# A change to a kernel

A Trainium2 kernel in Tile for eight cores. Each change is traced through the code before it is run; then its result is given, and at the end why.

## The inputs

From the reference program:

~~~python
kernel_name = 'mk_conv_attn_hybrid_d2_conv_nhwc128_90e233'
def setup_float32(seed: int = 0):
    np.random.seed(seed)
    _w = jnp.asarray
    def _rec_inputs():
        import jax
        import jax.numpy as jnp
        _gk = jax.random.key(0)
        x = -0.0005207 + 1.001 * jax.random.normal(jax.random.fold_in(_gk, 1), (4, 32, 128, 128), jnp.float32)
        return x
    x = _rec_inputs()
    def _L0_conv_setup():
        import jax, jax.numpy as jnp
        import numpy as np
        R = 2
        key = jax.random.key(0)
        k1, k2 = jax.random.split(key)
        x = jax.random.normal(k1, (4, 32, 128, 128), dtype=jnp.float32)
        gamma = jax.random.normal(k2, (1,), dtype=jnp.float32)
        return {'x': x, 'gamma': gamma}
    _L0_conv_all = _L0_conv_setup()
    _L0_conv_in = {k: v for k, v in _L0_conv_all.items() if k in ('gamma', )}
    del _L0_conv_all
    def _L1_attn_setup():
        import jax, jax.numpy as jnp
        import numpy as np
        B, N, D = (8, 8192, 128)
        H, KQ = (8, 64)
        key = jax.random.key(0)
        k1, k2, k3, k4 = jax.random.split(key, 4)
        std = 0.02
        x = jax.random.normal(k1, (B, N, D), dtype=jnp.float32)
        Wk = jax.random.normal(k2, (H, KQ, D), dtype=jnp.float32) * std
        Wq = jax.random.normal(k3, (H, KQ, D), dtype=jnp.float32) * std
        Wv = jax.random.normal(k4, (H, D, D), dtype=jnp.float32) * std
        return {'x': x, 'Wk': Wk, 'Wq': Wq, 'Wv': Wv}
    _L1_attn_all = _L1_attn_setup()
    _L1_attn_in = {k: v for k, v in _L1_attn_all.items() if k in ('Wk', 'Wq', 'Wv', )}
    del _L1_attn_all
    def _L1_ffn_setup():
        import jax, jax.numpy as jnp
        import numpy as np
        B, N, D, C, E, K = (8, 8192, 128, 128, 8, 2)
        key = jax.random.key(0)
        k0, k1, k2 = jax.random.split(key, 3)
        x = jax.random.normal(k0, (B, N, D), dtype=jnp.float32)
        router_w = jax.random.normal(k1, (D, E), dtype=jnp.float32) * 0.05
        router_b = jnp.zeros((E,), dtype=jnp.float32)
        expert_w = jax.random.normal(k2, (E, D, C), dtype=jnp.float32) * (1.0 / np.sqrt(D))
        expert_b = jnp.zeros((E, C), dtype=jnp.float32)
        return {'x': x, 'router_w': router_w, 'router_b': router_b, 'expert_w': expert_w, 'expert_b': expert_b}
    _L1_ffn_all = _L1_ffn_setup()
    _L1_ffn_in = {k: v for k, v in _L1_ffn_all.items() if k in ('router_w', 'router_b', 'expert_w', 'expert_b', )}
    del _L1_ffn_all
    return {
        "x": x,
        "L0_conv_gamma": _L0_conv_in["gamma"],
        "L1_attn_Wk": _L1_attn_in["Wk"],
        "L1_attn_Wq": _L1_attn_in["Wq"],
        "L1_attn_Wv": _L1_attn_in["Wv"],
        "L1_ffn_router_w": _L1_ffn_in["router_w"],
        "L1_ffn_router_b": _L1_ffn_in["router_b"],
        "L1_ffn_expert_w": _L1_ffn_in["expert_w"],
        "L1_ffn_expert_b": _L1_ffn_in["expert_b"],
    }
def setup_inputs():
    return {k: jnp.asarray(v).astype(jnp.bfloat16) for k, v in setup_float32(0).items()}
~~~

## The kernel

This version passes the check below. Parts that the changes do not touch are left out, as marked.

~~~python
from concourse import mybir, bass
from concourse.masks import make_identity
from concourse.replica_groups import get_cc_xor_peer_info
ACT = mybir.ActivationFunctionType
ALU = mybir.AluOpType
AX = mybir.AxisListType
ET = mybir.EngineType
f32 = mybir.dt.float32
bf16 = mybir.dt.bfloat16
N_ARMS = 512
CHUNKS = [(0, 4), (4, 3), (7, 3), (10, 2), (12, 2), (14, 2)]
def input_shard_spec():
    return {"x": (("core_a", "core_b"), None, "hbm", None)}
def peer(arm, xor):
    return get_cc_xor_peer_info(arm.logical, xor, node_id_4=arm.node_id_4)
def kernel(tc, ins, outs):
    nc = tc.nc
    out = outs[0]
    x = ins["x"]
    with (
        tc.manual_schedule(engines={ET.PE, ET.Activation, ET.DVE, ET.SP, ET.Pool}),
        tc.sbuf_pool(name="sb", bufs=1) as sb,
        tc.sbuf_pool(name="wk", bufs=4) as wk,
    ):
        T = sb.tile([128, 16, 128], bf16, name="T")
# ... lines 26 to 30 left out
        gam = sb.tile([128, 1], bf16, name="gam")
        wq = sb.tile([128, 4, 128], bf16, name="wq")
        wk_ = sb.tile([128, 4, 128], bf16, name="wk_")
        wv = sb.tile([128, 8, 128], bf16, name="wv")
        we = sb.tile([128, 8, 128], bf16, name="we")
        wr = sb.tile([128, 8], bf16, name="wr")
        rb = sb.tile([128, 8], bf16, name="rb")
        kb = sb.tile([32, 4, 128], bf16, name="kb")
        xres = sb.tile([128, 2, 8, 128], bf16, name="xres")
        ident = sb.tile([128, 128], bf16, name="ident")
        make_identity(nc, ident[:])
        nc.gpsimd.memset(kb[:], 0.0)
        qT = sb.tile([128, 16, 130], bf16, name="qT")
        qTp = sb.tile([128, 16, 130], bf16, name="qTp")
        qn = sb.tile([128, 16, 128], bf16, name="qn")
        qnp = sb.tile([128, 16, 128], bf16, name="qnp")
        nc.gpsimd.memset(qT[:, :, 128:130], 1.0)
        onesb = sb.tile([128, 1], bf16, name="onesb")
        nc.vector.memset(onesb[:], 1.0)
        mone = sb.tile([128, 1], f32, name="mone")
        nc.vector.memset(mone[:], -1.0)
        epsc = sb.tile([128, 1], f32, name="epsc")
        nc.vector.memset(epsc[:], 1e-5)
        cmat = sb.tile([128, 128], bf16, name="cmat")
        gamf = sb.tile([128, 1], f32, name="gamf")
        idg = sb.tile([128, 128], bf16, name="idg")
        rbf = sb.tile([128, 8], f32, name="rbf")
        def late_loads():
            nc.sync.dma_start(out=gam[:], in_=ins["L0_conv_gamma"][:].unsqueeze(0).broadcast_to([128, 1]))
            nc.sync.dma_start(out=wq[:], in_=ins["L1_attn_Wq"][:].rearrange("(j a) k d -> (a k) j d", a=2))
            nc.sync.dma_start(out=wk_[:], in_=ins["L1_attn_Wk"][:].rearrange("(j a) k d -> (a k) j d", a=2))
            nc.sync.dma_start(out=wv[:], in_=ins["L1_attn_Wv"][:].rearrange("h e d -> e h d"))
            nc.sync.dma_start(out=we[:], in_=ins["L1_ffn_expert_w"][:].rearrange("e d c -> d e c"))
            nc.sync.dma_start(out=wr[:], in_=ins["L1_ffn_router_w"][:, :])
            nc.sync.dma_start(out=rb[:], in_=ins["L1_ffn_router_b"][:].unsqueeze(0).broadcast_to([128, 8]))
            for k in range(4):
                nc.sync.dma_start(out=kb[k * 8:(k + 1) * 8, k, :], in_=ins["L1_ffn_expert_b"][:, :])
            xr = x[0].rearrange("c (e f h r) w -> e f r c h w", e=2, f=2, r=2)
            for e in range(2):
                for f in range(2):
                    for r in range(2):
                        p0 = f * 64 + r * 32
                        nc.sync.dma_start(out=xres[p0:p0 + 32, e], in_=xr[e, f, r])
        Mpeer = sb.tile([128, 128], bf16, name="Mpeer")
        every = sb.tile([128, 8, 16, 128], bf16, name="every")
        Mb = sb.tile([128, 128], bf16, name="Mb")
        T1p = sb.tile([128, 8, 4, 256], bf16, name="T1p")
        mine = sb.tile([128, 16, 128], bf16, name="mine")
        x1 = sb.tile([128, 2, 8, 128], bf16, name="x1")
        x1s = sb.tile([128, 2, 8, 128], bf16, name="x1s")
        x1sT = sb.tile([128, 2048], bf16, name="x1sT")
        idv = ident[:].rearrange("p (f r c) -> p f r c", f=2, r=2)
        def tokcols(t, e, h):
            return t.rearrange("p (h r e f c) -> p h e f r c", h=2, r=2, e=2, f=2, c=32)[:, h, e]
        with tc.collective(
            replica_groups=[list(range(8))],
            shared_outs=[qnp[:], qTp[:], Mpeer[:], T1p[:], every[:]],
            sems=5 + len(CHUNKS),
        ) as cc:
            st = sb.tile([128, 6, 16], f32, name="st")
            mv = sb.tile([128, 16], f32, name="mv")
            dm = sb.tile([128, 16], f32, name="dm")
            rstd = sb.tile([128, 16], f32, name="rstd")
            def gv(t, A, h):
                if A == 0:
                    return t.rearrange("p (e a g) -> p a e g", e=2, a=2)[:, 0]
                return t.rearrange("p (e a q h) -> p a h e q", e=2, a=2, q=2)[:, 1, h]
            def slots(A, h, xp):
                r = []
                for q in range(2):
                    for e in range(2):
                        for g in ((0, 1) if A == 0 else (h,)):
                            src = None
                            if xp is not None:
                                src = xp[q][:, e, g, :] if A == 0 else xp[h, q][:, e, :]
                            r.append((e, 4 * A + 2 * q + g, src))
                return r
            def ln_stats(A, h, xp):
                for e, s, src in slots(A, h, xp):
                    if src is None:
                        src = x1[:, e, s, :]
                    nc.vector.bn_stats(st[:, :, e * 8 + s], src)
            def ln_agg(A, h):
                mvv, dmv = gv(mv[:], A, h), gv(dm[:], A, h)
                nc.vector.tensor_tensor(dmv, gv(st[:, 1], A, h), gv(st[:, 4], A, h), ALU.subtract)
                nc.vector.tensor_tensor(mvv, gv(st[:, 2], A, h), gv(st[:, 5], A, h), ALU.add)
                nc.vector.tensor_tensor(dmv, dmv, dmv, ALU.mult)
                nc.vector.scalar_tensor_tensor(mvv, dmv, 32.0, mvv, ALU.mult, ALU.add)
            def ln_rstd(A, h):
                mvv = gv(mv[:], A, h)
                nc.scalar.activation(mvv, mvv, ACT.Ln, scale=1.0 / 128, bias=epsc[:])
                nc.scalar.activation(gv(rstd[:], A, h), mvv, ACT.Exp, scale=-0.5)
            def ln_apply(A, h, xp, n_act):
                sl = slots(A, h, xp)
                for i, (e, s, src) in enumerate(sl):
                    if src is None:
                        src = x1[:, e, s, :]
                    r = rstd[:, e * 8 + s:e * 8 + s + 1]
                    if i < len(sl) - n_act:
                        nc.vector.tensor_scalar(x1s[:, e, s, :], src, r, None, ALU.mult)
                    else:
                        nc.scalar.activation(x1s[:, e, s, :], src, ACT.Copy, scale=r)
            def xt_pe(A, tp, hs=(0, 1)):
                for h in hs:
                    for q in range(2):
                        for e in range(2):
                            nc.tensor.transpose(tokcols(tp[:, q * 512:(q + 1) * 512], e, h), x1s[:, e, 4 * A + 2 * q + h, :], ident[:])
# ... lines 138 to 141 left out
            ):
                pS_ctx = tc.psum_pool(name="pS", bufs=2)
                pS = pS_ctx.__enter__()
                def bank(name, dt=f32):
                    return pa.tile([128, 512 if dt == f32 else 1024], dt, name=name, tag="a")
                Tv = T[:].rearrange("p (q h r) (w s) -> p q r s h w", q=4, h=2, r=2, s=2)
                d2 = sb.tile([128, 16], f32, name="d2")
                ri = sb.tile([128, 16], f32, name="ri")
                qs = sa.tile([128, 16, 128], bf16, name="qs")
                tps, tns = {}, {}
                def pos_pe(q):
                    tp = bank(f"tp{q}", bf16)
                    for rr in range(4):
                        for h in range(2):
                            nc.tensor.transpose(tp[h * 64:(h + 1) * 64, rr * 128:(rr + 1) * 128],
                                                Tv[:, q, rr % 2, rr // 2, h], ident[:])
                    tps[q] = tp
                def pos_evac(q):
                    nc.vector.tensor_copy(qT[:, q * 4:q * 4 + 4, 0:128].rearrange("p b (r c) -> p b r c", r=4),
                                          tps[q][:, 0:512].rearrange("p (r b c) -> p b r c", r=4, b=4))
                def pos_sq(q, act):
                    for b in range(4):
                        t = q * 4 + b
                        jk = sp.tile([128, 128], bf16, name=f"jk{t}", tag="jk")
                        if b % 2 == 0 or not act:
                            nc.vector.tensor_tensor_reduce(out=jk[:], in0=qT[:, t, 0:128], in1=qT[:, t, 0:128], op0=ALU.mult,
                                                           op1=ALU.add, scale=1.0, scalar=0.0, accum_out=d2[:, t:t + 1])
                        else:
                            nc.scalar.activation(jk[:], qT[:, t, 0:128], ACT.Square, accum_out=d2[:, t:t + 1])
                def pos_ri(q):
                    g = slice(q * 4, q * 4 + 4)
                    nc.scalar.activation(ri[:, g], d2[:, g], ACT.Ln)
                    nc.scalar.activation(ri[:, g], ri[:, g], ACT.Exp, scale=-0.5)
                def pos_scale(q, act):
                    for b in range(4):
                        t = q * 4 + b
                        if b % 2 == 0 or not act:
                            nc.vector.tensor_scalar(qs[:, t, :], qT[:, t, 0:128], ri[:, t:t + 1], None, ALU.mult)
                        else:
                            nc.scalar.activation(qs[:, t, :], qT[:, t, 0:128], ACT.Copy, scale=ri[:, t:t + 1])
                def pos_tn(q):
                    tn = bank(f"tn{q}", bf16)
                    for b in range(4):
                        nc.tensor.transpose(tn[:, b * 128:(b + 1) * 128], qs[:, q * 4 + b, :], ident[:])
                    tns[q] = tn
                def pos_out(q, act=False):
                    dst = qn[:, q * 4:q * 4 + 4, :].rearrange("p a b -> p (a b)")
                    if act:
                        nc.scalar.copy(dst, tns[q][:, 0:512])
                    else:
                        nc.vector.tensor_copy(dst, tns[q][:, 0:512])
# ... lines 193 to 206 left out
                pos_evac(2)
                pos_evac(3)
                late_loads()
                own = list(range(16))
                halves = [[("o", t) for t in own] + [("p", t) for t in range(8, 16)] + [("p", t) for t in range(8)],
                          [("o", t) for t in range(8, 16)] + [("p", t) for t in range(8, 16)]]
                steps = [(A, k) for A in range(2) for k in halves[A]]
                Ss = {}
                qB = qn[:, 8:16, :].rearrange("p a (i x) -> p i a x", i=4)
                T1o = sa.tile([128, 8, 4, 256], bf16, name="T1o")
                T1x = sa.tile([128, 8, 4, 256], bf16, name="T1x")
                PBo = sa.tile([128, 8, 4, 256], bf16, name="PBo")
                PBp = sa.tile([128, 8, 4, 256], bf16, name="PBp")
                def score(i):
                    A, (src, t) = steps[i]
                    Sp = pS.tile([128, 1024], f32, name=f"S{i}", tag="S")
                    kt = qn[:, t, :] if src == "o" else qnp[:, t, :]
                    for j in range(2):
                        if A == 0:
                            rhs = qn[:, j * 4:j * 4 + 4, :].rearrange("p a b -> p (a b)")
                        else:
                            rhs = qB[:, 2 * j:2 * j + 2]
                        nc.tensor.matmul(Sp[:, j * 512:(j + 1) * 512], kt, rhs, start=True, stop=True)
                    Ss[i] = Sp
                def mirror(PT, src, a):
                    T1 = T1o if src == "o" else T1x
                    dst = T1[:].rearrange("p b j (a x) -> p a (b j) x", a=8)[:, a]
                    nc.vector.transpose(out=dst, in_=PT[:].rearrange("p (m y) -> p m y", y=32))
                def spread(T1, PB):
                    for i in range(4):
                        for j in range(4):
                            nc.sync.dma_start(out=PB[j * 32:(j + 1) * 32, :, i, :], in_=T1[i * 32:(i + 1) * 32, :, j, :])
                def exchange_p():
                    for arm in tc.SwitchCoreId([ET.Pool], n=N_ARMS):
                        p = peer(arm, 1)
                        cc.remote_dma(T1p[:], T1x[:], remote_sem=cc.sems[3], pid=p.peer_pid,
                                      routing_id=p.peer_routing_id, dma_engine_mask=p.peer_dma_mask)
                    cc.wait_inc(cc.sems[3], 16, acquire=[T1p[:]])
                    spread(T1p, PBp)
                def exchange():
                    for arm in tc.SwitchCoreId([ET.Pool], n=N_ARMS):
                        p = peer(arm, 1)
                        cc.remote_dma(qnp[:], qn[:], remote_sem=cc.sems[0], pid=p.peer_pid,
                                      routing_id=p.peer_routing_id, dma_engine_mask=p.peer_dma_mask)
                        cc.remote_dma(qTp[:], qT[:], remote_sem=cc.sems[1], pid=p.peer_pid,
                                      routing_id=p.peer_routing_id, dma_engine_mask=p.peer_dma_mask)
                    cc.wait_inc(cc.sems[0], 16, acquire=[qnp[:]])
                    cc.wait_inc(cc.sems[1], 16, acquire=[qTp[:]])
                Wd = {}
                def center(w, n):
                    s = sb.tile([128, n], f32, name=f"cs_{w.name}")
                    nc.vector.tensor_reduce(s[:], w[:], AX.X, ALU.add)
                    nc.vector.tensor_scalar(s[:], s[:], 1.0 / 128, None, ALU.mult)
                    o = sb.tile([128, n, 128], bf16, name=f"c_{w.name}")
                    nc.vector.tensor_tensor(o[:], w[:], s[:].unsqueeze(2).broadcast_to([128, n, 128]), ALU.subtract)
                    return o
                AT = sb.tile([128, 8, 128], bf16, name="AT")
                WvT = sb.tile([128, 1024], bf16, name="WvT")
                Wc = sb.tile([128, 1024], bf16, name="Wc")
                Rx = sb.tile([128, 9], bf16, name="Rx")
                def consts():
                    nc.vector.tensor_copy(gamf[:], gam[:])
                    nc.vector.tensor_copy(rbf[:], rb[:])
                    nc.vector.tensor_scalar(cmat[:], ident[:], -1.0 / 128, None, ALU.add)
                    nc.vector.tensor_scalar(idg[:], ident[:], gamf[:], None, ALU.mult)
                def w_center():
                    Wd["q"], Wd["k"], Wd["v"] = center(wq, 4), center(wk_, 4), center(wv, 8)
                def w_at(h2):
                    ps = bank(f"at{h2}")
                    for i in range(4):
                        pr = slice(64 * h2, 64 * h2 + 64)
                        nc.tensor.matmul(ps[:, i * 128:(i + 1) * 128], Wd["k"][pr, i, :], Wd["q"][pr, i, :], start=True, stop=True)
                    nc.vector.tensor_copy(AT[:, h2 * 4:h2 * 4 + 4, :].rearrange("p a b -> p (a b)"), ps[:])
                def w_vt():
                    ps = bank("wvt", bf16)
                    for h in range(8):
                        nc.tensor.transpose(ps[:, h * 128:(h + 1) * 128], Wd["v"][:, h, :], ident[:])
                    nc.vector.tensor_copy(WvT[:], ps[:])
                def w_c(j):
                    ps = bank(f"wc{j}")
                    nc.tensor.matmul(ps[:], cmat[:], we[:].rearrange("p e c -> p (e c)")[:, j * 512:(j + 1) * 512], start=True, stop=True)
                    nc.vector.tensor_copy(Wc[:, j * 512:(j + 1) * 512], ps[:])
                def w_r():
                    ps = bank("wr_")
                    nc.tensor.matmul(ps[:, 0:8], cmat[:], wr[:], start=True, stop=True)
                    nc.vector.tensor_copy(Rx[:, 0:8], ps[:, 0:8])
                    nc.vector.tensor_copy(Rx[:, 8:9], onesb[:])
                xqs = {}
                def post_scale(A, banks):
                    w = 3
                    if A not in xqs:
                        xqs[A] = (sb.tile([128, 8, 128], bf16, name=f"xq{A}"), sb.tile([128, 8], f32, name=f"rc{A}"))
                    xq, rc = xqs[A]
                    av = [a[:, 0:390].rearrange("p (a b) -> p a b", b=130) for a in accs[A]]
                    us = [(j, slice(w * j, min(w * j + w, 8)), min(w, 8 - w * j)) for j in banks]
                    for i in range(len(us) + 1):
                        if i < len(us):
                            j, u, n = us[i]
                            nc.vector.reciprocal(rc[:, u], av[j][:, 0:n, 128])
                        if i > 0:
                            j, u, n = us[i - 1]
                            nc.vector.tensor_tensor(xq[:, u, :], av[j][:, 0:n, 0:128],
                                                    rc[:, u].unsqueeze(2).broadcast_to([128, n, 128]), ALU.mult)
                def post_a(q):
                    t = bank(f"xpA{q}")
                    xp = t[:].rearrange("p (e h w) -> p e h w", e=2, h=2)
                    nc.tensor.matmul(xp, ident[:], xres[:, :, 2 * q:2 * q + 2, :], start=True, stop=False)
                    for hq in range(4):
                        f = hq % 2
                        for s_ in range(2):
                            o = xp[f * 64:f * 64 + 64, hq // 2].rearrange("p h (w s) -> p s (h w)", s=2)[:, s_]
                            nc.tensor.matmul(o, xqs[0][0][:, q * 4 + hq, s_ * 64:s_ * 64 + 64], idg[:],
                                             start=False, stop=(hq >= 2 and s_ == 1))
                    nc.vector.tensor_copy(x1[:, :, 2 * q:2 * q + 2, :], xp)
                def post_b_res(xp, h):
                    for q in range(2):
                        nc.tensor.matmul(xp[h, q], ident[:], xres[:, :, 4 + 2 * q + h, :], start=(h == 1 or q == 0), stop=False)
                def post_b(xp, i):
                    h, v = i // 2, i % 2
                    idx = idg[:].rearrange("p (e f x) -> p f e x", e=2, f=2)
                    for q in range(2):
                        for f in range(2):
                            for s_ in range(2):
                                o = xp[h, q][f * 64:f * 64 + 64].rearrange("p e (v x s) -> p v s e x", v=2, s=2)[:, v, s_]
                                nc.tensor.matmul(o, xqs[1][0][:, 2 * i + q, s_ * 64:s_ * 64 + 64], idx[:, f],
                                                 start=False, stop=(v == 1 and s_ == 1 and (q == 1 or h == 1)))
                fill = {
# ... lines 334 to 336 left out
                    3: [lambda: pos_tn(2), lambda: pos_out(2)],
                    4: [lambda: pos_tn(3), lambda: pos_out(3)],
                    5: [exchange],
                    18: [lambda: spread(T1o, PBo)],
                    24: [exchange_p, consts, w_center],
                    33: [lambda: w_c(0)], 34: [lambda: w_c(1)], 35: [w_r], 36: [lambda: w_at(0)], 37: [lambda: w_at(1)], 38: [w_vt],
                    40: [lambda: post_a(0)],
                    42: [lambda: post_a(1)],
                    43: [lambda: ln_stats(0, 0, None), lambda: ln_agg(0, 0)],
                    47: [lambda: ln_rstd(0, 0), lambda: ln_apply(0, 0, None, 0)],
                }
                accs = {}
                score(0)
                score(1)
                def av_mm(A, u, lhsT, V, first, last):
                    w = 3
                    nc.tensor.matmul(accs[A][u // w][:, (u % w) * 130:(u % w) * 130 + 129], lhsT, V,
                                     start=(first and u % w == 0), stop=(last and (u % w == w - 1 or u == 7)))
                def vals(src, t):
                    return qT[:, t, 0:129] if src == "o" else qTp[:, t, 0:129]
                for i, (A, (src, t)) in enumerate(steps):
                    first = i in (0, 32)
                    if first:
                        accs[A] = [bank(f"av{A}_{j}") for j in range(3)]
                    PT = sp.tile([128, 1024], bf16, name=f"PT{i}", tag="PT", bufs=6)
                    nc.scalar.activation(PT[:], Ss.pop(i)[:], ACT.Exp, bias=mone[:])
                    if A == 0 and t >= 8:
                        mirror(PT, src, t - 8)
                    for fn in fill.get(i, []):
                        fn()
                    if i + 2 < len(steps):
                        score(i + 2)
                    for u in range(8 if i < 47 else 0):
                        av_mm(A, u, PT[:, u * 128:(u + 1) * 128], vals(src, t), first, i == 31)
                    if i == 31:
                        post_scale(0, (0, 1, 2))
                def mirrored(us, srcs="op"):
                    for src in srcs:
                        PB = PBo if src == "o" else PBp
                        for t in range(8):
                            for u in us:
                                av_mm(1, u, PB[:, t, u // 2, (u % 2) * 128:(u % 2 + 1) * 128], vals(src, t), False, src == "p" and t == 7)
                pS_ctx.__exit__(None, None, None)
                with tc.psum_pool(name="pX", bufs=4) as pX:
                    def xbank(name):
                        return pX.tile([128, 512], f32, name=name, tag="x")
                    def v4(t):
                        return t[:].rearrange("p (e h w) -> p e h w", e=2, h=2)
# ... lines 385 to 388 left out
                    G = xbank("G")
                    def warm(n):
                        for _ in range(n):
                            nc.tensor.matmul(wt[:, 0:128], ident[:], ident[:], start=True, stop=True)
                    def gram(A, h):
                        sl = slots(A, h, None)
                        for n, (e, sg, _) in enumerate(sl):
                            t = x1s[:, e, sg, :]
                            nc.tensor.matmul(G[:, 0:128], t, t, start=(A == 0 and n == 0), stop=(A == 1 and h == 1 and n == 3))
                    def post_evac(h):
                        for q in range(2):
                            nc.scalar.copy(x1[:, :, 4 + 2 * q + h, :], xpB[h, q])
                    def t2_res(j, hs):
                        A, q = j // 2, j % 2
                        for h in hs:
                            for e in range(2):
                                nc.tensor.matmul(tokcols(tps[j][:], e, h), x1[:, e, 4 * A + 2 * q + h, :], idv,
                                                 start=(h == 0 and e == 0), stop=False)
                    def xt_evac(h):
                        nc.vector.tensor_copy(x1sT[:, 1024:2048].rearrange("p (q h t) -> p q h t", q=2, h=2)[:, :, h],
                                              xtB[:, 0:1024].rearrange("p (q h t) -> p q h t", q=2, h=2)[:, :, h])
                    xtA = bank("xtA", bf16)
                    mirrored((0, 1, 2), "o")
                    for u in range(8):
                        av_mm(1, u, PT[:, u * 128:(u + 1) * 128], vals(*steps[47][1]), False, False)
                    mirrored((0, 1, 2), "p")
                    post_scale(1, (0,))
                    xt_pe(0, xtA)
                    for q in range(2):
                        nc.vector.tensor_copy(x1sT[:, q * 512:(q + 1) * 512], xtA[:, q * 512:(q + 1) * 512])
                    mirrored((3, 4, 5))
                    post_b_res(xpB, 0)
                    post_b_res(xpB, 1)
                    post_b(xpB, 0)
                    post_scale(1, (1,))
                    gram(0, 0)
                    mirrored((6, 7), "o")
                    post_b(xpB, 1)
                    post_b(xpB, 2)
                    ln_stats(1, 0, xpB)
                    ln_agg(1, 0)
                    ln_rstd(1, 0)
                    ln_apply(1, 0, xpB, 4)
                    mirrored((6, 7), "p")
                    post_scale(1, (2,))
                    tps = {j: bank(f"t2p{j}") for j in range(2)}
                    t2_res(0, (0, 1))
                    post_b(xpB, 3)
# ... lines 437 to 450 left out
                    Gb = sb.tile([128, 128], bf16, name="Gb")
# ... lines 452 to 456 left out
                    t2_res(3, (0,))
                    post_evac(1)
                    if True:
                        T1f = T1o[:].rearrange("p b j x -> p (b j x)")
                        def small(name, dt=f32):
                            return pX.tile([128, 512 if dt == f32 else 1024], dt, name=name, tag="x")
                        def ybank(name):
                            return bank(name)
# ... lines 465 to 480 left out
                        for arm in tc.SwitchCoreId([ET.Pool], n=N_ARMS):
                            p = peer(arm, 1)
                            cc.remote_dma(Mpeer[:], Mb[:], remote_sem=cc.sems[2], pid=p.peer_pid,
                                          routing_id=p.peer_routing_id, dma_engine_mask=p.peer_dma_mask)
                        cc.wait_inc(cc.sems[2], 16, acquire=[Mpeer[:]])
                        t2T = T1f[:, 1024:3072].rearrange("p (a b) -> p a b", b=128)
                        sqT = T1f[:, 3072:5120].rearrange("p (a b) -> p a b", b=128)
# ... lines 488 to 492 left out
                        def t2_evac(j):
                            d = t2T[:, j * 4:j * 4 + 4, :].rearrange("p a b -> p (a b)")
                            if j % 2 == 0:
                                nc.vector.tensor_copy(d, tps[j][:])
                            else:
                                nc.scalar.copy(d, tps[j][:])
                        def t2_sq(j):
                            d = t2T[:, j * 4:j * 4 + 4, :].rearrange("p a b -> p (a b)")
                            dq = sqT[:, j * 4:j * 4 + 4, :].rearrange("p a b -> p (a b)")
                            if j % 2 == 0:
                                nc.vector.tensor_tensor(dq, d, d, ALU.mult)
                            else:
                                nc.scalar.activation(dq, tps[j][:], ACT.Square)
                        m2 = sb.tile([128, 16], f32, name="m2")
                        r2 = sb.tile([128, 16], f32, name="r2")
                        top = sb.tile([128, 16], f32, name="top")
                        rr2 = sb.tile([128, 16], f32, name="rr2")
                        lg = sb.tile([128, 16, 8], f32, name="lg")
                        ex = sb.tile([128, 16, 8], f32, name="ex")
                        l2 = sb.tile([128, 16, 8], f32, name="l2")
                        ww = sb.tile([128, 16, 8], f32, name="ww")
                        wb = sb.tile([128, 16, 8], bf16, name="wb")
                        def router_mm(H):
                            for k in range(8 * H, 8 * H + 8):
                                nc.tensor.matmul(RPs[H][:, k - 8 * H, 0:9], t2T[:, k, :], Rx[:], start=True, stop=True)
                            for k in range(8 * H, 8 * H + 8):
                                nc.tensor.matmul(RPs[H][:, k - 8 * H, 9:10], sqT[:, k, :], onesb[:], start=True, stop=True)
# ... lines 520 to 523 left out
                            def b8(t):
                                return t.unsqueeze(2).broadcast_to([128, 8, 8])
# ... lines 526 to 530 left out
                            def rs():
                                nc.scalar.activation(m, m, ACT.Ln, scale=1.0 / 128, bias=epsc[:])
                                nc.scalar.activation(r, m, ACT.Exp, scale=-0.5)
# ... lines 534 to 537 left out
                            def ex_():
                                tt(e, l, b8(tp_), ALU.subtract)
                                nc.scalar.activation(e, e, ACT.Exp)
# ... lines 541 to 549 left out
                        def router_b(H):
                            ks = slice(8 * H, 8 * H + 8)
                            nc.gpsimd.tensor_tensor(wb[:, ks], ex[:, ks], top[:, ks].unsqueeze(2).broadcast_to([128, 8, 8]), ALU.mult)
                        wT = sb.tile([32, 4, 128], bf16, name="wT")
                        def bias_prep(H):
                            wt_ps = small(f"wtp{H}", bf16)
                            for j in range(2):
                                k = 8 * H + 4 * j
                                nc.tensor.transpose(wt_ps[0:32, j * 128:(j + 1) * 128], wb[:, k:k + 4, :].rearrange("p a b -> p (a b)"), ident[:])
                            nc.scalar.copy(wT[:, 2 * H:2 * H + 2].rearrange("p a b -> p (a b)"), wt_ps[0:32, 0:256])
                        Ys, prs, ops = {}, {}, {}
                        chunk_of = {k: ci for ci, (k0, kn) in enumerate(CHUNKS) for k in range(k0, k0 + kn)}
                        def get_op(ci):
                            if ci not in ops:
                                ops[ci] = small(f"op{ci}")
                            return ops[ci]
                        def ymm(k):
                            Ys[k] = []
                            for j in range(2):
                                y = ybank(f"y{k}_{j}")
                                nc.tensor.matmul(y[:], t2T[:, k, :], Wc[:, j * 512:(j + 1) * 512], start=True, stop=True)
                                Ys[k].append(y)
                            ci = chunk_of[k]
                            j = k - CHUNKS[ci][0]
                            nc.tensor.matmul(get_op(ci)[:, j * 128:(j + 1) * 128], t2T[:, k, :], ident[:], start=(j == 0), stop=False)
                        NEV = 2
                        ysb = T1f[:, 5120:8192].rearrange("p (a b) -> p a b", b=1024)
                        def yevac(k, j):
                            nc.scalar.copy(ysb[:, k, j * 512:(j + 1) * 512], Ys[k][j][:])
                        def prod(k):
                            pr = wk.tile([128, 1024], bf16, name=f"pr{k}", tag="pr")
                            y0, y1 = Ys.pop(k)
                            prs[k] = pr
                            def io(e):
                                c = slice(e * 128, (e + 1) * 128)
                                if k < NEV:
                                    src = ysb[:, k, c]
                                else:
                                    src = (y0, y1)[e // 4][:, (e % 4) * 128:(e % 4 + 1) * 128]
                                return pr[:, c], src, ww[:, k, e:e + 1]
# ... lines 590 to 608 left out
                            nc.gpsimd.tensor_tensor(pr[:, 128:384], pr[:, 128:384], pr[:, 640:896], ALU.add)
                        def red(k, op, j, last):
                            o = op[:, j * 128:(j + 1) * 128]
                            es = list(range(8)) if k < NEV else [3, 0, 7, 1, 2]
                            for e in es:
                                nc.tensor.matmul(o, ident[:], prs[k][:, e * 128:(e + 1) * 128], start=False, stop=(last and e == es[-1]))
                        def bias(ci):
                            k0, kn = CHUNKS[ci]
                            k = k0
                            while k < k0 + kn:
                                n = min(k0 + kn, (k // 4 + 1) * 4) - k
                                nc.tensor.matmul(ops[ci][:, (k - k0) * 128:(k - k0 + n) * 128], wT[:, k // 4, :],
                                                 kb[:, k % 4:k % 4 + n, :].rearrange("p a b -> p (a b)"), start=False, stop=False)
                                k += n
                        def hot(n):
                            for _ in range(n):
                                nc.tensor.matmul(get_op(1)[:], ident[:], Wc[:, 0:512], start=True, stop=True)
# ... lines 626 to 683 left out
                        for ci, (k0, kn) in enumerate(CHUNKS):
# ... lines 685 to 704 left out
                            for arm in tc.SwitchCoreId([ET.Pool], n=N_ARMS):
                                r = arm.logical % 8
                                if r:
# ... lines 708 to 714 left out
                                    if ci == len(CHUNKS) - 1:
                                        cc.wait_inc(cc.sems[5 + ci], bin(p.peer_dma_mask).count("1") * len(CHUNKS),
                                                    acquire_for_writing=[mine[:]], block_collective=True)
                                else:
                                    cnt = 0
                                    for q in range(1, 8):
                                        cnt += bin(get_cc_xor_peer_info(arm.logical ^ q, q, node_id_4=arm.node_id_4).peer_dma_mask).count("1")
                                    cc.wait_inc(cc.sems[4 + ci], cnt, acquire=[every[:, :, k0:k0 + kn, :]])
                            stores(k0, kn)
~~~

## The check

Each version is built for the chip and then run in the instruction-level simulator with its race detector on. The run must end, and the outputs must be finite and agree with the reference within bounds. A version can fail by a data race, a semaphore race, a deadlock, NaN or inf, wrong values, a read of memory that it has not written, or a refusal by the build. The simulator fills memory that was never written with NaN and refuses most reads of bytes that still belong to an earlier tile. Tile gives a tile its slot at its first write; tiles of one tag take their slots in the order in which the code first writes them, while other ready work may be reordered; a deadlock over slots is found when the kernel is built.

## Change 1, to the kernel above

~~~diff
--- before.py
+++ after.py
@@ -74,7 +74,8 @@
         Mpeer = sb.tile([128, 128], bf16, name="Mpeer")
         every = sb.tile([128, 8, 16, 128], bf16, name="every")
         Mb = sb.tile([128, 128], bf16, name="Mb")
-        T1p = sb.tile([128, 8, 4, 256], bf16, name="T1p")
+        PBp = sb.tile([128, 2, 4, 4, 256], bf16, name="PBp")
+        PQp = [sb.tile([128, 4, 4, 128], bf16, name=f"PQp{A}") for A in range(2)]
         mine = sb.tile([128, 16, 128], bf16, name="mine")
         x1 = sb.tile([128, 2, 8, 128], bf16, name="x1")
         x1s = sb.tile([128, 2, 8, 128], bf16, name="x1s")
@@ -84,8 +85,8 @@
             return t.rearrange("p (h r e f c) -> p h e f r c", h=2, r=2, e=2, f=2, c=32)[:, h, e]
         with tc.collective(
             replica_groups=[list(range(8))],
-            shared_outs=[qnp[:], qTp[:], Mpeer[:], T1p[:], every[:]],
-            sems=5 + len(CHUNKS),
+            shared_outs=[qnp[:], qTp[:], Mpeer[:], PBp[:], PQp[0][:], PQp[1][:], every[:]],
+            sems=7 + len(CHUNKS),
         ) as cc:
             st = sb.tile([128, 6, 16], f32, name="st")
             mv = sb.tile([128, 16], f32, name="mv")
@@ -207,42 +208,67 @@
                 pos_evac(2)
                 pos_evac(3)
                 late_loads()
-                own = list(range(16))
-                halves = [[("o", t) for t in own] + [("p", t) for t in range(8, 16)] + [("p", t) for t in range(8)],
-                          [("o", t) for t in range(8, 16)] + [("p", t) for t in range(8, 16)]]
+                def full(src, t):
+                    return ((src, t, 0), (src, t, 1))
+                def pair(src, t):
+                    return ((src, t, 1), (src, t + 1, 1))
+                halves = [[full("o", t) for t in range(4)] + [pair("o", 4), pair("o", 6)] + [full("o", t) for t in range(8, 16)]
+                          + [full("p", t) for t in range(4)] + [full("p", t) for t in range(8, 16)] + [pair("p", 4), pair("p", 6)],
+                          [full("p", t) for t in range(8, 12)] + [full("o", t) for t in range(8, 12)]
+                          + [pair("p", 12), pair("p", 14), pair("o", 12), pair("o", 14)]]
                 steps = [(A, k) for A in range(2) for k in halves[A]]
+                NA, NS = len(halves[0]), len(steps)
                 Ss = {}
-                qB = qn[:, 8:16, :].rearrange("p a (i x) -> p i a x", i=4)
-                T1o = sa.tile([128, 8, 4, 256], bf16, name="T1o")
-                T1x = sa.tile([128, 8, 4, 256], bf16, name="T1x")
-                PBo = sa.tile([128, 8, 4, 256], bf16, name="PBo")
-                PBp = sa.tile([128, 8, 4, 256], bf16, name="PBp")
+                T1o = sa.tile([128, 2, 4, 4, 256], bf16, name="T1o")
+                T1x = sa.tile([128, 2, 4, 4, 256], bf16, name="T1x")
+                PBo = sa.tile([128, 2, 4, 4, 256], bf16, name="PBo")
+                TQo = sa.tile([128, 4, 4, 128], bf16, name="TQo")
+                TQx = qs[:].rearrange("p (j b) z -> p j b z", j=4)
+                PQo = sa.tile([128, 4, 4, 128], bf16, name="PQo")
                 def score(i):
-                    A, (src, t) = steps[i]
+                    A, halves_ = steps[i]
                     Sp = pS.tile([128, 1024], f32, name=f"S{i}", tag="S")
-                    kt = qn[:, t, :] if src == "o" else qnp[:, t, :]
-                    for j in range(2):
-                        if A == 0:
-                            rhs = qn[:, j * 4:j * 4 + 4, :].rearrange("p a b -> p (a b)")
-                        else:
-                            rhs = qB[:, 2 * j:2 * j + 2]
-                        nc.tensor.matmul(Sp[:, j * 512:(j + 1) * 512], kt, rhs, start=True, stop=True)
+                    for j, (src, t, v) in enumerate(halves_):
+                        kt = qn[:, t, :] if src == "o" else qnp[:, t, :]
+                        t0 = 8 * A + 4 * v
+                        nc.tensor.matmul(Sp[:, j * 512:(j + 1) * 512], kt, qn[:, t0:t0 + 4, :].rearrange("p a (i x) -> p i a x", i=4),
+                                         start=True, stop=True)
                     Ss[i] = Sp
                 def mirror(PT, src, a):
                     T1 = T1o if src == "o" else T1x
-                    dst = T1[:].rearrange("p b j (a x) -> p a (b j) x", a=8)[:, a]
+                    dst = T1[:].rearrange("p v j b (a x) -> p a (v j b) x", a=8)[:, a]
                     nc.vector.transpose(out=dst, in_=PT[:].rearrange("p (m y) -> p m y", y=32))
-                def spread(T1, PB):
+                def mirror_q(PT, src, a):
+                    T1 = TQo[:] if src == "o" else TQx
+                    dst = T1.rearrange("p j b (a x) -> p a (j b) x", a=4)[:, a]
+                    nc.vector.transpose(out=dst, in_=PT[:, 512:1024].rearrange("p (m y) -> p m y", y=32))
+                def spread():
                     for i in range(4):
                         for j in range(4):
-                            nc.sync.dma_start(out=PB[j * 32:(j + 1) * 32, :, i, :], in_=T1[i * 32:(i + 1) * 32, :, j, :])
-                def exchange_p():
+                            nc.sync.dma_start(out=PBo[j * 32:(j + 1) * 32, :, i].rearrange("p v b z -> p v (b z)"),
+                                              in_=T1o[i * 32:(i + 1) * 32, :, j].rearrange("p v b z -> p v (b z)"))
+                def spread_q():
+                    for i in range(4):
+                        for j in range(4):
+                            nc.sync.dma_start(out=PQo[j * 32:(j + 1) * 32, i].rearrange("p b z -> p (b z)"),
+                                              in_=TQo[i * 32:(i + 1) * 32, j].rearrange("p b z -> p (b z)"))
+                def send_spread(src, dst, sem, whole):
                     for arm in tc.SwitchCoreId([ET.Pool], n=N_ARMS):
                         p = peer(arm, 1)
-                        cc.remote_dma(T1p[:], T1x[:], remote_sem=cc.sems[3], pid=p.peer_pid,
-                                      routing_id=p.peer_routing_id, dma_engine_mask=p.peer_dma_mask)
-                    cc.wait_inc(cc.sems[3], 16, acquire=[T1p[:]])
-                    spread(T1p, PBp)
+                        pieces = []
+                        for i in range(4):
+                            for j in range(4):
+                                si, di = slice(i * 32, i * 32 + 32), slice(j * 32, j * 32 + 32)
+                                for v in range(2 if whole else 1):
+                                    sap, dap = (src[si, v, j], dst[di, v, i]) if whole else (src[si, j], dst[di, i])
+                                    pieces.append(([sap], [bass.Dst(dap, rid=p.peer_routing_id, pnc=p.peer_pid, write_sem=sem.sem)]))
+                        cc.remote_dma_fused([bass.RemoteDMATransfer(dma_engine_mask=p.peer_dma_mask, pieces=pieces)])
+                        cnt = bin(get_cc_xor_peer_info(arm.logical ^ 1, 1, node_id_4=arm.node_id_4).peer_dma_mask).count("1")
+                        cc.wait_inc(sem, cnt, acquire=[dst])
+                def exchange_p():
+                    send_spread(T1x[:], PBp[:], cc.sems[3], True)
+                def exchange_q(A):
+                    send_spread(TQx, PQp[A][:], cc.sems[5 + len(CHUNKS) + A], False)
                 def exchange():
                     for arm in tc.SwitchCoreId([ET.Pool], n=N_ARMS):
                         p = peer(arm, 1)
@@ -311,12 +337,14 @@
                     t = bank(f"xpA{q}")
                     xp = t[:].rearrange("p (e h w) -> p e h w", e=2, h=2)
                     nc.tensor.matmul(xp, ident[:], xres[:, :, 2 * q:2 * q + 2, :], start=True, stop=False)
-                    for hq in range(4):
-                        f = hq % 2
-                        for s_ in range(2):
-                            o = xp[f * 64:f * 64 + 64, hq // 2].rearrange("p h (w s) -> p s (h w)", s=2)[:, s_]
-                            nc.tensor.matmul(o, xqs[0][0][:, q * 4 + hq, s_ * 64:s_ * 64 + 64], idg[:],
-                                             start=False, stop=(hq >= 2 and s_ == 1))
+                    idx = idg[:].rearrange("p (e f x) -> p f e x", e=2, f=2)
+                    for i in range(4):
+                        h, v = i // 2, i % 2
+                        for f in range(2):
+                            for s_ in range(2):
+                                o = xp[f * 64:f * 64 + 64, :, h].rearrange("p e (v x s) -> p v s e x", v=2, s=2)[:, v, s_]
+                                nc.tensor.matmul(o, xqs[0][0][:, 4 * q + i, s_ * 64:s_ * 64 + 64], idx[:, f],
+                                                 start=False, stop=(i == 3 and s_ == 1))
                     nc.vector.tensor_copy(x1[:, :, 2 * q:2 * q + 2, :], xp)
                 def post_b_res(xp, h):
                     for q in range(2):
@@ -337,45 +365,75 @@
                     3: [lambda: pos_tn(2), lambda: pos_out(2)],
                     4: [lambda: pos_tn(3), lambda: pos_out(3)],
                     5: [exchange],
-                    18: [lambda: spread(T1o, PBo)],
-                    24: [exchange_p, consts, w_center],
-                    33: [lambda: w_c(0)], 34: [lambda: w_c(1)], 35: [w_r], 36: [lambda: w_at(0)], 37: [lambda: w_at(1)], 38: [w_vt],
-                    40: [lambda: post_a(0)],
-                    42: [lambda: post_a(1)],
-                    43: [lambda: ln_stats(0, 0, None), lambda: ln_agg(0, 0)],
-                    47: [lambda: ln_rstd(0, 0), lambda: ln_apply(0, 0, None, 0)],
+                    6: [spread_q],
+                    15: [spread],
+                    18: [lambda: exchange_q(0)],
+                    20: [consts, w_center],
+                    26: [exchange_p],
+                    29: [lambda: w_c(0)], 30: [lambda: w_c(1), w_r], 31: [lambda: w_at(0)], 32: [lambda: w_at(1), lambda: exchange_q(1)], 33: [w_vt],
+                    34: [lambda: post_a(0)],
+                    36: [lambda: post_a(1), spread_q],
+                    37: [lambda: ln_stats(0, 0, None), lambda: ln_agg(0, 0)],
+                    39: [lambda: ln_rstd(0, 0), lambda: ln_apply(0, 0, None, 0)],
                 }
                 accs = {}
                 score(0)
                 score(1)
-                def av_mm(A, u, lhsT, V, first, last):
-                    w = 3
-                    nc.tensor.matmul(accs[A][u // w][:, (u % w) * 130:(u % w) * 130 + 129], lhsT, V,
-                                     start=(first and u % w == 0), stop=(last and (u % w == w - 1 or u == 7)))
+                av_n = {}
+                def av_mm(A, u, lhsT, V):
+                    j, w = u // 3, u % 3
+                    n = av_n[A, j] = av_n.get((A, j), 0) + 1
+                    nc.tensor.matmul(accs[A][j][:, w * 130:w * 130 + 129], lhsT, V, start=(n == 1), stop=(n == 32 * min(3, 8 - 3 * j)))
                 def vals(src, t):
                     return qT[:, t, 0:129] if src == "o" else qTp[:, t, 0:129]
-                for i, (A, (src, t)) in enumerate(steps):
-                    first = i in (0, 32)
-                    if first:
+                def uq(A, v, i):
+                    return 4 * v + i if A == 0 else 2 * i + v
+                def av_step(i, PT):
+                    A, hs = steps[i]
+                    for c in range(8):
+                        src, t, v = hs[c // 4]
+                        av_mm(A, uq(A, v, c % 4), PT[:, c * 128:(c + 1) * 128], vals(src, t))
+                def mirrored_q(A, src, iq):
+                    PQ = PQo if src == "o" else PQp[A]
+                    for b in range(4):
+                        for i in iq:
+                            av_mm(A, uq(A, 0, i), PQ[:, i, b, :], vals(src, 8 * A + 4 + b))
+                late_m = {}
+                for i, (A, hs) in enumerate(steps):
+                    if i in (0, NA):
                         accs[A] = [bank(f"av{A}_{j}") for j in range(3)]
-                    PT = sp.tile([128, 1024], bf16, name=f"PT{i}", tag="PT", bufs=6)
+                    PT = sp.tile([128, 1024], bf16, name=f"PT{i}", tag="PT", bufs=7)
                     nc.scalar.activation(PT[:], Ss.pop(i)[:], ACT.Exp, bias=mone[:])
-                    if A == 0 and t >= 8:
-                        mirror(PT, src, t - 8)
-                    for fn in fill.get(i, []):
+                    src, t, v = hs[0]
+                    m = []
+                    if v == 0:
+                        if t // 8 == A:
+                            m = [lambda PT=PT, src=src, t=t: mirror_q(PT, src, t % 8)]
+                        else:
+                            m = [lambda PT=PT, src=src, t=t: mirror(PT, src, t - 8)]
+                    if i < 4:
+                        late_m.setdefault(4 + i // 2, []).extend(m)
+                        m = []
+                    for fn in m:
                         fn()
-                    if i + 2 < len(steps):
+                    for fn in fill.get(i, []) + late_m.get(i, []):
+                        fn()
+                    if i + 2 < NS:
                         score(i + 2)
-                    for u in range(8 if i < 47 else 0):
-                        av_mm(A, u, PT[:, u * 128:(u + 1) * 128], vals(src, t), first, i == 31)
-                    if i == 31:
+                    if i == NA - 1:
+                        mirrored_q(0, "p", range(4))
+                    if i < NS - 1:
+                        av_step(i, PT)
+                    if i == 15:
+                        mirrored_q(0, "o", range(4))
+                    if i == NA - 1:
                         post_scale(0, (0, 1, 2))
                 def mirrored(us, srcs="op"):
                     for src in srcs:
                         PB = PBo if src == "o" else PBp
                         for t in range(8):
                             for u in us:
-                                av_mm(1, u, PB[:, t, u // 2, (u % 2) * 128:(u % 2 + 1) * 128], vals(src, t), False, src == "p" and t == 7)
+                                av_mm(1, u, PB[:, t // 4, u // 2, t % 4, (u % 2) * 128:(u % 2 + 1) * 128], vals(src, t))
                 pS_ctx.__exit__(None, None, None)
                 with tc.psum_pool(name="pX", bufs=4) as pX:
                     def xbank(name):
@@ -409,20 +467,24 @@
                                               xtB[:, 0:1024].rearrange("p (q h t) -> p q h t", q=2, h=2)[:, :, h])
                     xtA = bank("xtA", bf16)
                     mirrored((0, 1, 2), "o")
-                    for u in range(8):
-                        av_mm(1, u, PT[:, u * 128:(u + 1) * 128], vals(*steps[47][1]), False, False)
+                    av_step(NS - 1, PT)
                     mirrored((0, 1, 2), "p")
+                    mirrored_q(1, "p", (0, 1))
+                    mirrored_q(1, "o", (0, 1))
                     post_scale(1, (0,))
                     xt_pe(0, xtA)
                     for q in range(2):
                         nc.vector.tensor_copy(x1sT[:, q * 512:(q + 1) * 512], xtA[:, q * 512:(q + 1) * 512])
                     mirrored((3, 4, 5))
+                    mirrored_q(1, "p", (2,))
+                    mirrored_q(1, "o", (2,))
                     post_b_res(xpB, 0)
                     post_b_res(xpB, 1)
                     post_b(xpB, 0)
                     post_scale(1, (1,))
                     gram(0, 0)
                     mirrored((6, 7), "o")
+                    mirrored_q(1, "o", (3,))
                     post_b(xpB, 1)
                     post_b(xpB, 2)
                     ln_stats(1, 0, xpB)
@@ -430,6 +492,7 @@
                     ln_rstd(1, 0)
                     ln_apply(1, 0, xpB, 4)
                     mirrored((6, 7), "p")
+                    mirrored_q(1, "p", (3,))
                     post_scale(1, (2,))
                     tps = {j: bank(f"t2p{j}") for j in range(2)}
                     t2_res(0, (0, 1))
@@ -457,7 +520,7 @@
                     t2_res(3, (0,))
                     post_evac(1)
                     if True:
-                        T1f = T1o[:].rearrange("p b j x -> p (b j x)")
+                        T1f = T1o[:].rearrange("p v j b x -> p (v j b x)")
                         def small(name, dt=f32):
                             return pX.tile([128, 512 if dt == f32 else 1024], dt, name=name, tag="x")
                         def ybank(name):
~~~

### Trace

1. The hunks in order.
 - `T1p` goes. `PBp` moves to `sb` as [128,2,4,4,256], and two `PQp` tiles are added.
 - `shared_outs` gains the new receive tiles, and `sems` goes from 11 to 13.
 - `steps` is rebuilt from `full` and `pair`. `T1o/T1x/PBo` are reshaped, `TQo/PQo` are new, and `TQx` is a view of `qs`. `score`, `mirror`, `mirror_q`, `spread`, `spread_q` and `send_spread` are new or rewritten.
 - `post_a` takes the index form of `post_b`.
 - `fill` is renumbered, `av_mm` counts its flags, PT gets 7 slots, and mirrors of steps 0 to 3 are delayed.
 - The tail adds `mirrored_q` calls, and `T1f` follows the new shape.

2. Step lists. A=0 has 4+2+8+4+8+2 = 28 entries, so NA=28; A=1 has 4+4+4 = 12, so NS=40. Full o0-3 are steps 0-3, pairs 4-5, o8-15 steps 6-13, p0-3 steps 14-17, p8-15 steps 18-25, pairs 26-27. A=1: p8-11 are 28-31, o8-11 are 32-35, pairs 36-39. The last `fill` key is 39, so every entry runs.

3. Does every key meet every query once? For A=0, v=1 chunks get 24 full plus 4 pairs of two, which is 32. v=0 chunks get 24 plus `mirrored_q` 2×4, again 32. For A=1, v=1 gets 8+8+16 from `mirrored`; v=0 gets 8+8+16. The `stop` count `32 * min(3, 8 - 3 * j)` gives 96, 96, 64 and agrees with both.

4. Start flags. `start=(n == 1)` falls on the first matmul in each bank. For A=1 the chunk order is u=0,2,4,6,1,3,5,7, so bank 1 starts with u=4. The Trainium skill's PSUM page says the first flagged matmul clears bits of the whole bank and later unflagged ones overwrite where clear; u=3 and u=5 use disjoint columns and come later. Sound.

5. Mirror layout. `mirror` gives T1[pi·32+y, v, j, b, a·32+px] = PT[pi·32+px, (v,j,b,y)]. `spread` places this at PBo[j·32+y, v, i=pi, b]. `mirrored` reads `PB[:, t // 4, u // 2, t % 4, ...]`, so key tile is 4v+b and u=2i+(half). This matches `uq(1, v, i)`. `mirror_q` takes columns 512:1024, and `PQ[:, i, b, :]` pairs with `vals(src, 8 * A + 4 + b)` and `uq(A, 0, i)`. For the peer, transposing my-key × its-query turns into its-key × my-query on arrival. Correct.

6. `post_a`. A=0 chunk u=4q+i holds tiles 4q..4q+3, rows i·32+x. The new output `xp[f * 64:f * 64 + 64, :, h]` with w=(v x s) yields [64, 2, 32], and `idx[:, f]` is [128, 2, 32]; both have 64 columns. h=i//2, v=i%2 as in `post_b`, and the identity matmul opens the whole bank. Sound.

7. Writes before reads. `TQo` is completed by delayed mirrors at steps 4 and 5; `spread_q` is at 6 and its reader after step 15. `T1o` is complete at 13, spread at 15. `T1x` is complete at 25 and `exchange_p` is at 26. PT0 to PT3 are last mirrored at 5, while PT7 takes a slot at step 7. The second `TQo` fill is 32-35 and `spread_q` 36; these local DMAs and tile accesses are tracked under the tile's own name. Qnp is first needed by score(14) at i=12, with `exchange` at 5.

8. Tail banks. `post_scale(1,(0,))` follows u=0,1,2 with iq 0,1 (u=0,2). Bank 1 follows iq 2 (u=4), bank 2 iq 3 (u=6). All counts are reached before each read.

9. Semaphores. Indices in use are 0-3, 4-9 for chunk arrivals, 10 for the sender's last wait, and 11, 12 for `exchange_q`. 13 covers them with no sharing. The arrival count is the popcount of the sender's mask, the form the chunk loop uses. How many increments a fused transfer of 16 or 32 pieces posts rests on left-out lines 708-714.

10. Space. Removed: 16384 (`T1p`) and 16384 (old `PBp`). Added: 16384, 8192 (`PQp`), 8192 (`TQo/PQo`), 2048 (PT). Net +2048. The printed tiles sum to roughly 210,000 bytes against about 212,800, with some lines left out, so the total cannot be formed exactly from the print. A refusal is possible, not shown.

11. `TQx` is written twice. Round one: DVE at steps 14-17, sent by `exchange_q(0)` at 18. Round two: DVE at steps 28-31, sent at 32. Is the first send known to have finished reading before step 28 overwrites it? The send is `cc.remote_dma_fused([bass.RemoteDMATransfer(dma_engine_mask=p.peer_dma_mask, pieces=pieces)])`; the only semaphore it names is `write_sem` in the `Dst`, raised on the peer. The local `wait_inc(sem, cnt, acquire=[dst])` waits for the peer's data into `PQp[0]`, in the other direction.

12. Could another chain close it? At step 27 `mirrored_q(0, "p")` makes PE wait for `PQp[0]`, then `post_scale(0)` on DVE waits for PE, and step 28's transpose follows on DVE. That proves the peer's send landed here. The peer issues its send before waiting for this core's, so it proves nothing about this core's read. `exchange_p` at 26 does come after the peer's wait on Pool, but no DVE instruction before step 28 needs `PBp`; it is first read in the tail.

13. Might a sender's read be ordered without a wait? The last chunk shows the sender waiting explicitly with `acquire_for_writing=[mine[:]]` on `cc.sems[5 + ci]`, so a source of a fused send is released through a local semaphore that the kernel waits for. No such semaphore or wait exists for `TQx`. `qn`, `qT`, `T1x` are never rewritten after their sends, so only `TQx` is exposed. The Trainium skill's DMA page gives the author only the completion semaphore for ordering.

14. Weighing. Arithmetic, flags and layouts close. The foremost fault is the rewrite of `TQx` by `mirror_q` at step 28 against the read by the first `exchange_q`, which nothing printed orders. The space total ranks behind it, as do the increments of the fused send. The forecast is a data race on `TQx`; a pass would need the builder to order the send's read by itself.

Verdict before the run: it fails with a data race (chance of passing: 36 in 100).

### Result

The version passed the check.

## Why change 1 passed

A near version was refused by the build:

~~~text
AssertionError: expected contiguous dims after the partition dim: ap=[[8192, 32], [4096, 2], [1, 1024]]
~~~

From that version to this one:

~~~diff
--- before.py
+++ after.py
@@ -260,7 +260,7 @@
                             for j in range(4):
                                 si, di = slice(i * 32, i * 32 + 32), slice(j * 32, j * 32 + 32)
-                                sap = src[si, :, j].rearrange("p v b z -> p v (b z)") if whole else src[si, j].rearrange("p b z -> p (b z)")
-                                dap = dst[di, :, i].rearrange("p v b z -> p v (b z)") if whole else dst[di, i].rearrange("p b z -> p (b z)")
-                                pieces.append(([sap], [bass.Dst(dap, rid=p.peer_routing_id, pnc=p.peer_pid, write_sem=sem.sem)]))
+                                for v in range(2 if whole else 1):
+                                    sap, dap = (src[si, v, j], dst[di, v, i]) if whole else (src[si, j], dst[di, i])
+                                    pieces.append(([sap], [bass.Dst(dap, rid=p.peer_routing_id, pnc=p.peer_pid, write_sem=sem.sem)]))
                         cc.remote_dma_fused([bass.RemoteDMATransfer(dma_engine_mask=p.peer_dma_mask, pieces=pieces)])
                         cnt = bin(get_cc_xor_peer_info(arm.logical ^ 1, 1, node_id_4=arm.node_id_4).peer_dma_mask).count("1")
~~~

The message states the deciding rule, contiguous dims after the partition dim, and the lines that differ tie it to an operand of a fused remote piece. It does not say which operand: `src[si, :, j]` and `dst[di, :, i]` have the same steps. The local `spread` keeps that pattern and builds, so the rule is not one for the plain DMAs.

`T1x` and `PBp` are [128, 2, 4, 4, 256], a row of 8192 elements with a step of 4096 over `v` and 1024 over `j`. The near version's `src[si, :, j]` kept both values of `v`, two runs of 1024 elements 4096 apart: exactly the refused `[[8192, 32], [4096, 2], [1, 1024]]`.

Here `for v in range(2 if whole else 1)` fixes `v`, so `src[si, v, j]` and `dst[di, v, i]` are each one run of 4 × 256 = 1024. The quarter form `src[si, j]` is one run of 4 × 128 = 512. All 32 or 16 pieces are legal.

Arrivals hold too: `PQp[0]` and `PQp[1]` are separate with separate semaphores, so a second send cannot overwrite unread data of the first. `acquire=[dst]` makes local readers wait for the count.

The second `mirror_q` fill of `TQx` was not reported against the first send's read. Likely Tile orders it: its access history records the send as a reader of `TQx`, and a later write waits for a recorded reader. No printed semaphore shows this, and the simulator pass settles nothing for a chip.

The trace in hindsight. Step 13 went wrong. From `acquire_for_writing=[mine[:]]` it inferred that a fused send's source is released only by a semaphore written in the kernel. One explicit wait on `mine` does not prove that. `send_spread` names `sap` as a source of the transfer, and Tile tracks write-after-read by access history, so missing kernel text was not evidence of a missing order; the printed code left this open rather than faulty.

Step 12 also errs in placing "the peer's wait on Pool" before `exchange_p`: a plain `cc.wait_inc` executes nothing and holds later users of the acquired buffers. Its finding that receiving `PQp[0]` proves nothing about this core's own read stands.

No step tested the shape of `(src[si, v, j], dst[di, v, i])` for legality, where the near version broke; the tile shapes give the strides. Step 14's "foremost fault" rests on step 13 and falls with it. Step 9 was right to leave open how many increments a fused transfer posts, since `cnt` is only the count announced; the run met it.

To carry over. When a send is cut into fused pieces, write out each operand's steps after the partition dim. Before calling a rewritten send source a race, separate what the kernel waits for itself from what Tile records for the send's operands.
